# A change to a kernel

A Trainium2 kernel in raw Bass. Each change is traced through the code before it is run; then its result is given, and at the end why.

## The inputs

From the reference program:

~~~python
kernel_name = 'mk_lm_tower_d1_tok_ids768_r4_295233'
~~~

The reference program's inputs, by name, type and shape:

~~~text
x: int32 [32, 256]
mask_BS_i1_0: int32 [32, 256]
L0_tok_emb_word: float32 [8000, 192]
L0_tok_emb_pos: float32 [1024, 192]
L0_tok_emb_ln_s: float32 [192]
L0_tok_emb_ln_b: float32 [192]
L0_tok_Wq: float32 [4, 192, 192]
L0_tok_bq: float32 [4, 192]
L0_tok_Wk: float32 [4, 192, 192]
L0_tok_bk: float32 [4, 192]
L0_tok_Wv: float32 [4, 192, 192]
L0_tok_bv: float32 [4, 192]
L0_tok_Wo: float32 [4, 192, 192]
L0_tok_bo: float32 [4, 192]
L0_tok_ln1_s: float32 [4, 192]
L0_tok_ln1_b: float32 [4, 192]
L0_tok_W1: float32 [4, 192, 768]
L0_tok_b1: float32 [4, 768]
L0_tok_W2: float32 [4, 768, 192]
L0_tok_b2: float32 [4, 192]
L0_tok_ln2_s: float32 [4, 192]
L0_tok_ln2_b: float32 [4, 192]
L0_attn_W_attn: float32 [192, 576]
L0_attn_b_attn: float32 [576]
L0_attn_W_proj: float32 [192, 192]
L0_attn_b_proj: float32 [192]
L0_ffn_gate_weight: float32 [16, 192]
L0_ffn_Wg: float32 [16, 768, 192]
L0_ffn_Wu: float32 [16, 768, 192]
L0_ffn_Wd: float32 [16, 192, 768]
L0_ffn_Ws_g: float32 [384, 192]
L0_ffn_Ws_u: float32 [384, 192]
L0_ffn_Ws_d: float32 [192, 384]
~~~

## The kernel

This version passes the check below. Parts that the changes do not touch are left out, as marked.

~~~python
import numpy as np
import concourse.bass as bass
from concourse import mybir
from collections import namedtuple
from contextlib import ExitStack
F32 = mybir.dt.float32
BF16 = mybir.dt.bfloat16
I32 = mybir.dt.int32
ALU = mybir.AluOpType
ACT = mybir.ActivationFunctionType
AX = mybir.AxisListType.X
P = 128
D = 192
DC = 96
NH = 12
DH = 16
S = 256
W = 64
T = S // P
FF = 768
FC = FF // P
FS = 384
FSC = FS // P
E = 16
NST = 2
SLOTS = 6
STK = P
D64 = 64
SIG0 = D + D64
XROW = SIG0 + E
NEG_BAND = -1.0e30
NEG_KEY = -1.0e30
M_FLOOR = -4.0e9
SCALE = 0.25
ST = (0, 1)
BAND_COLS = [(0, 0, 192), (192, 64, 192)]
CAUSAL_Q = [(0, 0, 128), (128, 0, 256)]
CAUSAL_K = [(0, 0, 256), (256, 128, 128)]
SCOLS = 384
TOK_STACK_LINKS = 1
CAUSAL_STACK_LINKS = 11
MAX_LINKS = 2
TOK_BACK_LINKS = 6
MASK_LINKS = 1
FFN_LINKS = 3
CAUSAL_BACK_LINKS = 5
SCORE_LINKS = 1
NPAIR = 3
UP_BEGIN = (0, 1, 2)
# ... lines 50 to 55 stand in the diff
        m = np.zeros((P, SCOLS), np.float32)
        for t, (c, f0, w) in enumerate(ranges):
            part = (t * P + np.arange(P))[:, None]
            free = (f0 + np.arange(w))[None, :]
            m[:, c:c + w] = fn(part, free)
        return m
    band = lambda a, b: np.where(np.abs(a - b) <= W, 0.0, NEG_BAND)
    masks = np.stack([
        cols(BAND_COLS, band),
        cols(BAND_COLS, band),
        cols(CAUSAL_Q, lambda q, k: np.where(k <= q, 0.0, NEG_BAND)),
        cols(CAUSAL_K, lambda k, q: np.where(k <= q, 0.0, NEG_BAND)),
    ]).astype(np.float32)
    far = cols(BAND_COLS, lambda a, b: np.where((np.abs(a // W - b // W) <= 1) & (np.abs(a - b) > W), -NEG_BAND, 0.0))
    pad = np.zeros((P, T), np.float32)
    pad[:W, 0] = W
    pad[-W:, -1] = W
    inv = (1.0 / 10000.0 ** (np.arange(0, DH, 2, dtype=np.float32) / DH)).astype(np.float32)
    fr = np.arange(S, dtype=np.float32)[:, None] * inv[None, :]
    cos, sin = np.cos(fr).astype(np.float32), np.sin(fr).astype(np.float32)
    rope = np.zeros((P, T, 3, DH), np.float32)
    for t in range(T):
        rope[:, t, 0] = np.repeat(cos[t * P:(t + 1) * P], 2, axis=1)
        rope[:, t, 1, 0:8] = -sin[t * P:(t + 1) * P]
        rope[:, t, 2, 0:8] = sin[t * P:(t + 1) * P]
    return {"c_eye": np.eye(P, dtype=np.float32), "c_masks": masks, "c_far": np.concatenate([far, pad], 1).astype(np.float32), "c_rope": rope}
def select_constants(n, seg):
    r = np.arange(P)
    same = (r[:, None] // seg == r[None, :] // seg)
    before = same & (r[:, None] < r[None, :])
    nblk = n // seg // P
    tile = (np.arange(seg)[None, :] * nblk + np.arange(nblk)[:, None]).astype(np.float32)
    bits = (1 << np.arange(29, -1, -1)).astype(np.int32)
    return {
        "c_same": same.astype(np.float32), "c_before": before.astype(np.float32),
        "c_bits": np.broadcast_to(bits[None], (P, 30)).copy(),
        "c_iota": np.broadcast_to(np.arange(32, dtype=np.float32)[None], (P, 32)).copy(),
        "c_part": np.arange(P, dtype=np.float32)[:, None].copy(),
        "c_strip": (r[:, None] % 32 == np.arange(32)[None, :]).astype(np.float32),
        "c_tile": np.broadcast_to(tile.reshape(1, -1), (P, seg * nblk)).copy(),
    }
def wait_apart(eng, sem, value, held, held_value):
    eng.lower_val(value)
    eng.wait_ge(held, held_value)
    eng.wait_ge(sem, value)
class Semaphores:
    def __init__(self, nc):
        self.nc, self.all = nc, []
    def __call__(self, name):
        self.all.append(self.nc.alloc_semaphore(name))
        return self.all[-1]
    def lift(self, sems):
        for s in sems:
            self.nc.sync.sem_inc(s, 1)
        self.nc.all_engine_barrier()
    def close(self):
        self.nc.clear_and_free_semaphores(self.all)
        self.nc.all_engine_barrier()
        self.all = []
class Phase:
    def __init__(self, sems, counts, tag, lifted):
        self.n, self.lifted = counts, lifted
        self.sem = {k: [sems(f"{tag}_{k}{s}") for s in ST] for k in counts}
        sems.lift([x for k in lifted for x in self.sem[k]])
    def value(self, key, it, k=None):
        n = self.n[key]
        return it * n + ((n if k is None else k) + (key in self.lifted))
    def wait(self, eng, key, s, it, k=None):
        assert k != 0 or key in self.lifted, key
        eng.wait_ge(self.sem[key][s], self.value(key, it, k))
    def wait_apart(self, eng, key, s, it, k, held, held_value):
        wait_apart(eng, self.sem[key][s], self.value(key, it, k), held, held_value)
    def inc(self, ins, key, s):
        ins.then_inc(self.sem[key][s], 16 if key in ("h_in", "am_in", "h_st", "x_st", "y_st", "s_st", "xp", "mr", "mT", "r_in") else 1)
def build(nc, a, out, B, L, V):
    ctx = ExitStack()
    with ctx:
# ... lines 133 to 140 left out
        am_d = nc.dram_tensor("am_d", [B + NST, SCOLS], F32, kind="Internal").ap()
        ids_d = nc.dram_tensor("ids_d", [E, CAP], I32, kind="Internal").ap()
# ... lines 143 to 145 left out
def embed(nc, a, hbuf, am_d, B, V, HROWS):
# ... lines 147 to 151 left out
    MASK_LINKS = 15
    with ExitStack() as ctx:
        sb = lambda name, shape, dt: ctx.enter_context(nc.sbuf_tensor("emb_" + name, shape, dt))
# ... lines 155 to 178 left out
        def _(sp):
# ... lines 180 to 183 left out
            sp.wait_ge(chain, MASK_LINKS)
# ... lines 185 to 214 left out
        def _(dve):
# ... lines 216 to 238 left out
            assert n[0] == MASK_LINKS, n
# ... lines 240 to 270 left out
def tower(nc, a, hbuf, am_d, xs, sd, out, B, L):
# ... lines 272 to 275 left out
    with ExitStack() as ctx:
        sb = lambda name, shape, dt: ctx.enter_context(nc.sbuf_tensor(name, shape, dt))
        sbs = lambda name, shape, dt: [sb(f"{name}{s}", shape, dt) for s in ST]
        sem = Semaphores(nc)
        banks = [ctx.enter_context(nc.psum_tensor(f"banks{s}", [P, 4, 512], F32)) for s in ST]
        bank = [[banks[s][:, i, :] for i in range(4)] for s in ST]
        wqk = sb("wqk", [DC + 1, 2, 2 * D], F32)
        wv = sb("wv", [DC + 1, 2, D], F32)
        wo = sb("wo", [DC + 1, 2, D], F32)
        w1 = sb("w1", [P, 2, FF], F32)
        w2 = sb("w2", [P, FC, D], F32)
        vec = sb("vec", [P, 3 * D], F32)
        vec2 = sb("vec2", [P, 2 * D], F32)
        b1 = sb("b1", [P, FC], F32)
        L1S, L1B, B2 = (vec[:, i * D:(i + 1) * D] for i in range(3))
        L2S, L2B = (vec2[:, i * D:(i + 1) * D] for i in range(2))
        eye = sb("eye", [P, P], F32)
        eyeb = sb("eyeb", [P, P], BF16)
        maskf = sb("maskf", [P, 4, SCOLS], F32)
        maskb = sb("maskb", [P, 4, SCOLS], BF16)
        far = sb("far", [P, SCOLS + T], F32)
        rope = sb("rope", [P, T, 3, DH], F32)
        kb_i = sb("kb_i", [P, NT], I32)
        kb = sb("kb", [P, NT + T], F32)
        amc = sb("amc", [P, NT], F32)
        live = sb("live", [P, NT + T], F32)
        amp = sb("amp", [P, NT], F32)
        half = sb("half", [P, T], F32)
        hcur = sbs("hcur", [P, T, D], F32)
        hTa = sbs("hTa", [DC + 1, 2, S], F32)
        hT = sbs("hT", [DC + 1, 2, S], F32)
        nT = sbs("nT", [P, 2, S], F32)
        qk = sbs("qk", [P, T, 2, NH, DH], F32)
        rem = sbs("rem", [P, T, 2, NH, DH], F32)
        vaug = sbs("vaug", [P, T, NH, 32], F32)
        stack = sbs("stack", [P, T, 2, NH, STK], BF16)
        qkT = sbs("qkT", [P, 2 * NH, S], BF16)
        qT = [x[:, 0:NH, :] for x in qkT]
        kT = [x[:, NH:2 * NH, :] for x in qkT]
        oT = sbs("oT", [P, 3 * S], F32)
        mx = sbs("mx", [P, T, NH], F32)
        rows_of = lambda c: slice(0, DC + 1 - c)
        mrow = sbs("mrow", [P, T, P], BF16)
        mrT = sbs("mrT", [P, T, P], BF16)
        NPT = 8
        pT = sbs("pT", [P, NPT, SCOLS], F32)
        amb = sbs("amb", [P, SCOLS], F32)
        mseq = sbs("mseq", [P, SCOLS], BF16)
        den = sbs("den", [P, T, NH], F32)
        att = sbs("att", [P, T, D], F32)
        resid = sbs("resid", [P, T, D], F32)
        resid2 = sbs("resid2", [P, T, D], F32)
        h1 = sbs("h1", [P, T, D], F32)
        hout = sbs("hout", [P, T, D], F32)
        stt = sbs("stt", [P, T, 6], F32)
        mv = sbs("mv", [P, T, 2], F32)
        ve = sbs("ve", [P, T], F32)
        rstd = sbs("rstd", [P, T], F32)
        shift = sbs("shift", [P, T], F32)
        zero = sb("zero", [P, 1], F32)
        spare = sbs("spare", [P, 2], F32)
        gw = sb("gw", [P, 2, E], F32)
        xr = sbs("xr", [P, T, XROW], F32)
        sig = sbs("sig", [P, T, E], F32)
        sT = sbs("sT", [E, S], F32)
        w_qk, w_v, w_back, w_ffn = sem("w_qk"), sem("w_v"), sem("w_back"), sem("w_ffn")
        c_in, c_ok, kb_ok, half_ok = sem("c_in"), sem("c_ok"), sem("kb_ok"), sem("half_ok")
        common = dict(
            h_in=16, r_in=16, hT_ps=1, hT=1, qk_ps=2, v_ps=1, qk=2, v=1, stk=1, xp=32,
            qh=2, sc1=NH, mx=NH // 2, m=1, mr=16, mT=16, sc2=NH, p=NH, pv=NH, ot=1, otT_ps=2, att=1,
            aT_ps=1, aT=1, wo_ps=1, var1=1, rstd1=1, h1=1, h1T_ps=1, h1T=1)
# ... lines 347 to 353 stand in the diff
        flat_pT = lambda s: pT[s][:].rearrange("p a b -> p (a b)")
        def pe_transposes(src, dst):
            for c in range(2):
                for t in range(T):
                    last = nc.tensor.transpose(dst[0:DC, c * S + t * P:c * S + (t + 1) * P],
                                               src[:, t, c * DC:(c + 1) * DC], eye[:])
            return last
        def pe_hidden_T(ph, pe, G, F, causal):
            s = G.s
            if F:
                ph.wait(pe, "mx", F.s, F.it, 5)
            ph.wait(pe, "x0" if causal else "h_in", s, G.it)
            ph.inc(pe_transposes((h1 if causal else hcur)[s], bank[s][0]), "hT_ps", s)
        def pe_qk(ph, pe, G, F):
            s = G.s
            ph.wait(pe, "hT", s, G.it)
            if F:
                ph.wait(pe, "mx", F.s, F.it)
            if G.wqk is not None:
                pe.wait_ge(w_qk, G.wqk)
            for t in range(T):
                for c in range(2):
                    last = nc.tensor.matmul(bank[s][1 + t][:, 0:2 * D], hTa[s][rows_of(c), c, t * P:(t + 1) * P],
                                            wqk[rows_of(c), c, :], start=(c == 0), stop=(c == 1))
                ph.inc(last, "qk_ps", s)
        def pe_v(ph, pe, V):
            s = V.s
            dst = bank[s][0]
            if V.wv is not None:
                pe.wait_ge(w_v, V.wv)
            for t in range(T):
                for c in range(2):
                    last = nc.tensor.matmul(dst[:, t * D:(t + 1) * D], hTa[s][rows_of(c), c, t * P:(t + 1) * P],
                                            wv[rows_of(c), c, :], start=(c == 0), stop=(c == 1))
            ph.inc(last, "v_ps", s)
        def pe_mask(ph, dst, mask):
            part = lambda x: x[:, 0:SCOLS]
            if ph is not tok:
                part = lambda x: x[:, 0:SCOLS].rearrange("p (x c) -> p x c", c=P)[:, 0:3:2, :]
            nc.tensor.matmul(part(dst), eyeb[:], part(mask), start=True, stop=ph is not tok)
        def pe_scores1(ph, pe, F, K, h, masks, qcols, causal):
            s = F.s
            if h == 0:
                ph.wait(pe, "xp", s, F.it)
            if h == 0:
                ph.wait(pe, "v", s, F.it)
            if h == 0 and K:
                ph.wait(pe, "y" if causal else "r2", K.s, K.it, 0)
            if h == 1:
                ph.wait(pe, "h1T", s, F.it, 0)
# ... lines 404 to 414 stand in the diff
            if h == 1 and V:
                ph.wait(pe, "qk", V.s, V.it)
            if h == 0:
# ... lines 418 to 431 stand in the diff
            if g == 0:
                ph.wait(pe, "v", s, K.it)
            if g == 2 and ph is not tok:
                ph.wait(pe, "sT", s, K.it, 0)
            ph.wait(pe, "p", s, K.it, 4 * g + 4)
            dst = bank[s][2 + g // 2]
            at = (g % 2) * S
            (_, _, w0), (c1, f1, w1_) = kcols
            parts = [(0, 0, 0, w0), (1, c1, f1, w0 - f1), (1, c1 + w0 - f1, w0, f1 + w1_ - w0)]
            parts = [part for part in parts if part[3]]
            for n, (t, c0, f0, w) in enumerate(parts):
                for j in range(4):
                    last = nc.tensor.matmul(dst[32 * j:32 * j + 32, at + f0:at + f0 + w],
                                            vaug[s][:, t, 4 * g + j, :], pT[s][:, (4 * g + j) % NPT, c0:c0 + w],
                                            start=(n == 0), stop=(n == len(parts) - 1), tile_position=(0, 32 * j))
                    if n == len(parts) - 1:
                        ph.inc(last, "pv", s)
        def pe_output(ph, pe, K):
            s = K.s
            ph.wait(pe, "ot", s, K.it)
            for t in range(T):
                for g in range(3):
                    last = nc.tensor.transpose(bank[s][1 + t][:, g * P:(g + 1) * P],
                                               oT[s][:, g * S + t * P:g * S + (t + 1) * P], eye[:])
                ph.inc(last, "otT_ps", s)
        def pe_att_T(ph, pe, K):
            ph.wait(pe, "att", K.s, K.it)
            ph.inc(pe_transposes(att[K.s], bank[K.s][3]), "aT_ps", K.s)
        def pe_project(ph, pe, K):
            s = K.s
            ph.wait(pe, "aT", s, K.it)
            if K.wb is not None:
                pe.wait_ge(w_back, K.wb)
            for t in range(T):
                for c in range(2):
                    last = nc.tensor.matmul(bank[s][1][:, t * D:(t + 1) * D], hT[s][rows_of(c), c, t * P:(t + 1) * P],
                                            wo[rows_of(c), c, :], start=(c == 0), stop=(c == 1))
            ph.inc(last, "wo_ps", s)
        def pe_h1_T(ph, pe, K, src):
            s = K.s
            ph.wait(pe, "h1", s, K.it)
            for t in range(T):
                nc.tensor.transpose(bank[s][1][:, t * P:(t + 1) * P], src[s][:, t, 0:P], eye[:])
                last = nc.tensor.transpose(bank[s][1][:, S + t * P:S + (t + 1) * P], src[s][:, t, D64:D], eye[:])
            ph.inc(last, "h1T_ps", s)
        def up_bank(s, f):
            return (bank[s][0], bank[s][3], bank[1 - s][2], bank[s][1], bank[s][2], bank[1 - s][3])[f][:, 0:S]
        def up_cols(ph, f):
            at = f * P if ph is tok else (f % 2) * FS + (f // 2) * P
            return slice(at, at + P)
        def pe_up(ph, pe, B, G, F, steps):
            s = B.s
            if steps is UP_BEGIN:
                ph.wait(pe, "h1T", s, B.it)
            if steps is UP_BEGIN and ph is tok:
                pe.wait_ge(w_ffn, B.wf)
            if steps is UP_BEGIN and F:
                ph.wait(pe, "mx", F.s, F.it)
            if steps is UP_BEGIN and not F:
                ph.wait(pe, "r2" if ph is tok else "y", 1 - s, B.it, s)
            for f in steps:
                if f == 3 and G:
                    ph.wait(pe, "qk", G.s, G.it)
                if f == 5 and ph is not tok:
                    ph.wait(pe, "ex", s, B.it)
                nc.tensor.matmul(up_bank(s, f), w1[:, f % 2, up_cols(ph, f)], nT[s][:, f % 2, :], start=True, stop=False)
            for f in range(0, FC, 2) if steps is UP_REST else ():
                for i, rows in ((0, slice(D64, P)), (1, slice(0, D64))):
                    last = nc.tensor.matmul(up_bank(s, f + i), w1[rows, 1 - i, up_cols(ph, f + i)], nT[s][rows, 1 - i, :],
                                            start=False, stop=True)
                    ph.inc(last, "w1_ps" if ph is tok else "sh_ps", s)
        def pe_down(ph, pe, B, slices):
            s = B.s
            for f in slices:
                ph.wait(pe, "g", s, B.it, f + 1)
                for t in range(T):
                    last = nc.tensor.matmul(bank[1 - s][0][:, t * D:(t + 1) * D],
                                            flat_pT(s)[:, f * S + t * P:f * S + (t + 1) * P], w2[:, f, :],
                                            start=(f == 0 and t == 0), stop=(f == FC - 1), skip_group_check=True)
            if f == FC - 1:
                ph.inc(last, "w2_ps", s)
        def pe_logits(ph, pe, B):
            s = B.s
            ph.wait(pe, "h1T", s, B.it)
            for t in range(T):
                for c in range(2):
                    last = nc.tensor.matmul(bank[1 - s][3][:, t * E:(t + 1) * E], nT[s][:, c, t * P:(t + 1) * P], gw[:, c, :],
                                            start=(c == 0), stop=(c == 1))
            ph.inc(last, "lg_ps", s)
        def pe_scores_T(ph, pe, B):
# ... lines 522 to 524 left out
            for t in range(T):
                last = nc.tensor.transpose(bank[s][3][0:E, t * P:(t + 1) * P], xr[s][:, t, SIG0:XROW], eye[:])
            ph.inc(last, "sT_ps", s)
        def pe_shared_down(ph, pe, B, V):
# ... lines 529 to 531 left out
            for t in range(T):
                for f in range(FSC):
                    if t == 0:
                        ph.wait(pe, "sh", s, B.it, f + 1)
                    last = nc.tensor.matmul(bank[1 - s][0][:, t * D:(t + 1) * D],
# ... lines 537 to 539 left out
        def pe_scores(ph, pe, V, F, K):
            causal = ph is not tok
            qcols, kcols, masks = (CAUSAL_Q, CAUSAL_K, 2) if causal else (BAND_COLS, BAND_COLS, 0)
            for i in range(NH + LEAD):
                if F and i >= LEAD:
                    pe_scores1(ph, pe, F, K, i - LEAD, masks, qcols, causal)
                if K and i < NH:
                    pe_scores2(ph, pe, K, V, i, kcols)
                if K and i in PROD:
                    pe_products(ph, pe, K, PROD.index(i), kcols)
        def tensor_token(ph, pe, G, V, F, K, B):
# ... lines 551 to 560 left out
                pe_att_T(ph, pe, K)
            if B:
                pe_up(ph, pe, B, G, F, UP_BEGIN)
            if K:
                pe_project(ph, pe, K)
            if B:
                pe_up(ph, pe, B, G, F, UP_REST)
            if B and V:
                ph.wait(pe, "v", V.s, V.it)
            if B:
                pe_down(ph, pe, B, range(0, NPAIR))
            if K:
                pe_h1_T(ph, pe, K, h1)
            if B:
                pe_down(ph, pe, B, range(NPAIR, FC))
        def tensor_causal(ph, pe, G, V, F, K, B):
            pe_scores(ph, pe, V, F, K)
            if V:
                pe_v(ph, pe, V)
            if G:
                pe_hidden_T(ph, pe, G, F, True)
            if K:
                pe_output(ph, pe, K)
            if G:
                pe_qk(ph, pe, G, F)
            if K:
                pe_att_T(ph, pe, K)
            if B:
                pe_up(ph, pe, B, G, F, UP_BEGIN)
            if K:
                pe_project(ph, pe, K)
            if B:
                pe_logits(ph, pe, B)
                pe_up(ph, pe, B, G, F, UP_REST)
                pe_scores_T(ph, pe, B)
                pe_shared_down(ph, pe, B, V)
            if K:
                pe_h1_T(ph, pe, K, xr)
        def act_v(ph, act, V, K, causal):
            s = V.s
            ph.wait(act, "v_ps", s, V.it)
            if K:
                ph.wait(act, "pv", K.s, K.it)
            ph.inc(nc.scalar.copy(vaug[s][:, :, :, 0:DH],
                                  bank[s][0][:, 0:2 * D].rearrange("p (t h d) -> p t h d", t=T, h=NH)), "v", s)
        def act_top(ph, act, G):
            s = G.s
            ph.wait(act, "xp", s, G.it, 0)
            for t in range(T):
                ph.wait(act, "qk_ps", s, G.it, t + 1)
                ph.inc(nc.scalar.activation(stack[s][:, t].rearrange("p s h (m d) -> p (s h) m d", d=DH)[:, :, 0, :],
                                            bank[s][1 + t][:, 0:2 * D].rearrange("p (x d) -> p x d", d=DH), ACT.Copy,
                                            scale=live[:, bass.ds(G.pair * (NST * T) + s * T + t, 1)]), "qh", s)
        def act_qk(ph, act, G):
            s = G.s
            for t in range(T):
                ph.wait(act, "qk_ps", s, G.it, t + 1)
                ph.inc(nc.scalar.copy(qk[s][:, t].rearrange("p s h d -> p (s h d)"), bank[s][1 + t][:, 0:2 * D]), "qk", s)
        def act_probabilities(ph, act, K):
            s = K.s
            for h in range(NH):
                ph.wait(act, "sc2", s, K.it, h + 1)
# ... lines 623 to 628 stand in the diff
            ph.inc(nc.scalar.copy(oT[s][:, 2 * S:3 * S], bank[s][3][:, 0:S]), "ot", s)
        def act_hidden(ph, act, G):
            ph.wait(act, "hT_ps", G.s, G.it)
            ph.inc(nc.scalar.copy(hTa[G.s][0:DC], bank[G.s][0][0:DC, :]), "hT", G.s)
        def act_att(ph, act, K):
            ph.wait(act, "aT_ps", K.s, K.it)
            ph.inc(nc.scalar.copy(hT[K.s][0:DC], bank[K.s][3][0:DC, :]), "aT", K.s)
        def act_h1(ph, act, K):
            ph.wait(act, "h1T_ps", K.s, K.it)
            ph.inc(nc.scalar.copy(nT[K.s][:], bank[K.s][1][:]), "h1T", K.s)
        def act_norm(ph, act, K):
            s = K.s
            ph.wait(act, "x_st", s, K.it, 0)
            ph.wait(act, "nm", s, K.it)
            for dst, src in ((slice(0, D), slice(0, D)), (slice(D, SIG0), slice(P, D))):
                for t in range(T):
                    last = nc.scalar.activation(xr[s][:, t, dst], hout[s][:, t, src], ACT.Identity,
                                                bias=shift[s][:, t:t + 1], scale=rstd[s][:, t:t + 1])
            ph.inc(last, "h1", s)
        def table(ph, B, k, func):
            ph.inc(nc.scalar.activation(spare[B.s][:, k:k + 1], zero[:], func), "tb", B.s)
        def scalar_token(ph, act, G, V, F, K, B):
            if K:
                act_probabilities(ph, act, K)
            if G:
                act_hidden(ph, act, G)
            if V:
                act_v(ph, act, V, K, False)
            if G:
                act_top(ph, act, G)
            if K:
                act_att(ph, act, K)
            if B:
                s = B.s
                ph.wait(act, "tb", s, B.it, 0)
                table(ph, B, 0, ACT.Gelu)
                act.wait_ge(w_ffn, B.wf)
                for f in range(FC):
                    ph.wait(act, "w1_ps", s, B.it, f + 1)
                    ph.inc(nc.scalar.activation(flat_pT(s)[:, f * S:(f + 1) * S],
                                                up_bank(s, f), ACT.Gelu, bias=b1[:, f:f + 1]), "g", s)
                table(ph, B, 1, ACT.Exp)
            if K:
                act_h1(ph, act, K)
        def scalar_causal(ph, act, G, V, F, K, B):
            if K:
                act_probabilities(ph, act, K)
            if V:
                act_v(ph, act, V, K, True)
            if G:
                act_hidden(ph, act, G)
                act_qk(ph, act, G)
            if K:
                act_att(ph, act, K)
            if B:
                s = B.s
                ph.wait(act, "lg_ps", s, B.it)
                ph.inc(nc.scalar.activation(sig[s][:], bank[1 - s][3][:, 0:T * E].rearrange("p (t e) -> p t e", e=E),
                                            ACT.Exp, scale=-1.0), "ex", s)
                ph.wait(act, "tb", s, B.it, 0)
                table(ph, B, 0, ACT.Silu)
                for f in range(FSC):
# ... lines 691 to 694 left out
            if B:
                ph.wait(act, "sT_ps", s, B.it)
                ph.wait(act, "s_st", s, B.it, 0)
                ph.inc(nc.scalar.copy(sT[s][:], bank[s][3][0:E, 0:S]), "sT", s)
# ... lines 699 to 709 left out
            def inc(self, ins):
                self.k += 1
                ins.then_inc(self.ph.sem[self.key][self.s], 1)
            def wait(self):
                self.dve.wait_ge(self.ph.sem[self.key][self.s], self.base + self.k)
# ... lines 715 to 730 left out
        def norm_scale(ch, it, x, dst, key, done):
            s = ch.s
            ch.ph.wait(ch.dve, key, s, it)
            for t in range(T):
                last = nc.vector.tensor_scalar(dst[:, t, :], x[:, t, :], mv[s][:, t, 0:1],
# ... lines 736 to 751 left out
        def dve_rest(ph, dve, G):
            s = G.s
            for t in range(T):
                ph.wait(dve, "qh", s, G.it, t + 1)
                ph.inc(nc.vector.scalar_tensor_tensor(
                    rem[s][:, t].rearrange("p s h d -> p (s h) d"),
                    bank[s][1 + t][:, 0:2 * D].rearrange("p (x d) -> p x d", d=DH),
# ... lines 759 to 787 left out
        def dve_stack(ph, dve, F, cols):
# ... lines 789 to 793 left out
            for w, dst, src in ((0, 2, 0), (0, 4, 0), (0, 3, 1), (1, 3, 0), (1, 5, 0), (1, 2, 1)):
                nc.vector.tensor_copy(side(w)[:, :, :, dst], side(w)[:, :, :, src])
# ... lines 796 to 798 left out
        def dve_row_max(ph, dve, F, p, qcols):
# ... lines 800 to 802 left out
            if qcols is BAND_COLS:
                last = nc.vector.tensor_reduce(mx[s][:, :, at].rearrange("p t h -> p h t"),
                                               src[:, :, 0:SCOLS].rearrange("p h (t k) -> p h t k", t=T), AX, ALU.max)
            else:
                for t, (c0, _, w) in enumerate(qcols):
                    last = nc.vector.tensor_reduce(mx[s][:, t, at], src[:, :, c0:c0 + w], AX, ALU.max)
            ph.inc(last, "mx", s)
        def dve_maxima(ph, dve, ch, F):
            s = F.s
            ph.wait(dve, "mx", s, F.it)
            ch.inc(nc.vector.tensor_scalar(mx[s][:], mx[s][:], M_FLOOR, None, ALU.max))
            ch.link(lambda: nc.vector.tensor_copy(mrow[s][:, :, 0:NH], mx[s][:]))
            ch.wait()
            ph.inc(nc.vector.tensor_tensor(mrow[s][:, :, NH:2 * NH], mx[s][:], mrow[s][:, :, 0:NH], ALU.subtract), "m", s)
            ch.end()
        def o_tokens(s, t):
            return bank[s][1 + t][:, 0:SCOLS].rearrange("p (h d) -> p h d", d=32)
        def dve_sums(ph, dve, ch, K, am):
            s = K.s
            ph.wait(dve, "otT_ps", s, K.it)
            for t in range(T):
                if am is not None:
# ... lines 825 to 847 left out
        def vector_token(ph, dve, G, V, F, K, B):
# ... lines 849 to 857 left out
            if K:
                ph.wait(dve, "wo_ps", s, K.it)
                ph.wait(dve, "r_in", s, K.it)
                bc.inc(nc.vector.tensor_tensor(flat_tok(h1[s]), bank[s][1][:, 0:2 * D], flat_tok(resid[s]), ALU.add))
# ... lines 862 to 875 left out
            if B:
                b = B.s
                fc = Chain(ph, dve, B, "b2")
                ph.wait(dve, "w2_ps", b, B.it)
                ph.wait(dve, "hb2", b, B.it)
                ph.wait(dve, "h_st", b, B.it, 0)
                ph.inc(nc.vector.tensor_tensor(flat_tok(hout[b]), bank[1 - b][0][:, 0:2 * D], flat_tok(resid2[b]), ALU.add),
                       "r2", b)
            if V:
                dve_row_max(ph, dve, V, 0, BAND_COLS)
            if B:
                ph.wait(dve, "r2", b, B.it)
# ... lines 888 to 890 left out
            if B:
                norm_mean(fc)
                norm_var(fc, "var2", 1e-12)
# ... lines 894 to 900 left out
            if B:
                norm_finish(fc, B.it, hout[b], "rstd2", L2B, "h2")
# ... lines 903 to 907 left out
        def vector_causal(ph, dve, G, V, F, K, B):
# ... lines 909 to 914 left out
                        dve_stack(ph, dve, V, slice(NT, NT + T))
                    if p == 3:
                        input_norm_begin(ph, dve, F._replace(it=F.it + 1))
                    if p == 4:
                        input_norm_end(ph, dve, F._replace(it=F.it + 1))
                dve_maxima(ph, dve, Chain(ph, dve, F, "fl"), F)
            if K:
                s = K.s
                bc = Chain(ph, dve, K, "bl")
                dve_sums(ph, dve, bc, K, None)
                dve_divide(ph, dve, bc, K, False)
            if G:
                sc = Chain(ph, dve, G, "sl")
                for t in range(T):
                    ph.wait(dve, "qk", G.s, G.it, t + 1)
                    rotary(sc.link, G.s, t)
            if K:
                ph.wait(dve, "wo_ps", s, K.it)
                ph.wait(dve, "r_in", s, K.it)
                bc.inc(nc.vector.tensor_tensor(flat_tok(hout[s]), bank[s][1][:, 0:2 * D], flat_tok(resid[s]), ALU.add))
                bc.wait()
                norm_stats(bc, hout[s])
                norm_mean(bc)
                norm_var(bc, "var1", 1e-5)
                bc.end()
            if B:
                b = B.s
                gc = Chain(ph, dve, B, "b2")
                ph.wait(dve, "ex", b, B.it)
                gc.inc(nc.vector.tensor_scalar(sig[b][:], sig[b][:], 1.0, None, ALU.add))
                gc.wait()
                ph.inc(nc.vector.reciprocal(xr[b][:, :, SIG0:XROW], sig[b][:]), "sig", b)
                gc.end()
            if K:
                ph.wait(dve, "rstd1", s, K.it)
                ph.inc(nc.vector.scalar_tensor_tensor(shift[s][:], mv[s][:, :, 0], -1.0, rstd[s][:], ALU.mult, ALU.mult),
                       "nm", s)
            if B:
                for f in range(FSC):
                    ph.wait(dve, "sg", b, B.it, f + 1)
                    ph.wait(dve, "sh_ps", b, B.it, 2 * f + 2)
                    ph.inc(nc.vector.tensor_tensor(flat_pT(b)[:, (FSC + f) * S:(FSC + f + 1) * S],
                                                   flat_pT(b)[:, f * S:(f + 1) * S], up_bank(b, 2 * f + 1), ALU.mult),
                           "sh", b)
            if G:
                dve_split(ph, dve, sc, G)
            if B:
                ph.wait(dve, "dn_ps", b, B.it)
                ph.wait(dve, "y_st", b, B.it, 0)
                ph.inc(nc.vector.tensor_tensor(flat_tok(att[b]), bank[1 - b][0][:, 0:2 * D], flat_tok(hout[b]), ALU.add), "y", b)
        def input_rstd(ph, pool, s, it):
            ph.wait(pool, "var0", s, it)
            ph.inc(nc.gpsimd.tensor_tensor(rstd[s][:], ve[s][:], half[:], ALU.pow), "rstd0", s)
        def pool_rstd(ph, pool, turn, var, done):
            s = turn.s
            ph.wait(pool, var, s, turn.it)
            ph.inc(nc.gpsimd.tensor_tensor(rstd[s][:], ve[s][:], half[:], ALU.pow), done, s)
        def pool_masks(ph, pool, F):
            s = F.s
            mc = Chain(ph, pool, F, "ml")
            ph.wait(pool, "am_in", s, F.it)
            ph.wait(pool, "h1", s, F.it, 0)
            mc.inc(nc.gpsimd.tensor_tensor(amb[s][:], far[:, 0:SCOLS], amb[s][:], ALU.mult))
# ... lines 978 to 983 stand in the diff
            if K:
                s = K.s
                pool_rstd(ph, pool, K, "var1", "rstd1")
                pool.wait_ge(w_back, K.wb)
# ... lines 988 to 995 stand in the diff
            if K:
                pool_rstd(ph, pool, K, "var1", "rstd1")
        def sp_maxima(ph, sp, F, held, held_value):
            s = F.s
            ph.wait_apart(sp, "m", s, F.it, None, held, held_value)
            sp.wait_ge(held, held_value)
            ph.inc(sp.dma_start_transpose(mrT[s][:], mrow[s][:].rearrange("p t c -> p (t c)")), "mr", s)
            ph.wait_apart(sp, "mr", s, F.it, None, held, held_value)
            sp.wait_ge(held, held_value)
            ph.inc(sp.dma_start(qkT[s][DC + 1:DC + 3, 0:NH, :], mrT[s][0:2 * NH].rearrange("p t c -> p (t c)")), "mT", s)
        def turn(s, it, pair, layer):
            return Turn(s, it, pair, (layer + 1) * 16, (layer + 1) * 16, (layer + 1) * 32, (layer + 1) * 64)
        def token_layers(eng, half_of):
            half_of(tok, eng, turn(0, 0, 0, 0), None, None, None, None)
            half_of(tok, eng, turn(1, 0, 0, 0), turn(0, 0, 0, 0), None, None, None)
            half_of(tok, eng, turn(0, 1, 1, 0), turn(1, 0, 0, 0), turn(0, 0, 0, 0), None, None)
            half_of(tok, eng, turn(1, 1, 1, 0), turn(0, 1, 1, 0), turn(1, 0, 0, 0), turn(0, 0, 0, 0), None)
            with eng.Fori(0, L - 1) as l:
                token_layer(eng, half_of, l, False)
            token_layer(eng, half_of, L - 1, True)
        def token_layer(eng, half_of, l, last):
            with eng.Fori(0, PAIRS - 2) as i:
                it = l * PAIRS + i
                half_of(tok, eng, turn(0, it + 2, i + 2, l), turn(1, it + 1, i + 1, l), turn(0, it + 1, i + 1, l),
                        turn(1, it, i, l), turn(0, it, i, l))
                half_of(tok, eng, turn(1, it + 2, i + 2, l), turn(0, it + 2, i + 2, l), turn(1, it + 1, i + 1, l),
                        turn(0, it + 1, i + 1, l), turn(1, it, i, l))
            n, it = PAIRS - 2, l * PAIRS + (PAIRS - 2)
            new = lambda s, it, pair: None if last else turn(s, it, pair, l + 1)
            half_of(tok, eng, new(0, it + 2, 0), turn(1, it + 1, n + 1, l), turn(0, it + 1, n + 1, l), turn(1, it, n, l),
                    turn(0, it, n, l))
            half_of(tok, eng, new(1, it + 2, 0), new(0, it + 2, 0), turn(1, it + 1, n + 1, l), turn(0, it + 1, n + 1, l),
                    turn(1, it, n, l))
            half_of(tok, eng, new(0, it + 3, 1), new(1, it + 2, 0), new(0, it + 2, 0), turn(1, it + 1, n + 1, l),
                    turn(0, it + 1, n + 1, l))
            half_of(tok, eng, new(1, it + 3, 1), new(0, it + 3, 1), new(1, it + 2, 0), new(0, it + 2, 0),
                    turn(1, it + 1, n + 1, l))
        def causal_layer(eng, half_of, ph):
            seq = lambda s, i: Turn(s, i, i, None, None, None, None)
            half_of(ph, eng, seq(0, 0), None, None, None, None)
            half_of(ph, eng, seq(1, 0), seq(0, 0), None, None, None)
            half_of(ph, eng, seq(0, 1), seq(1, 0), seq(0, 0), None, None)
            half_of(ph, eng, seq(1, 1), seq(0, 1), seq(1, 0), seq(0, 0), None)
            with eng.Fori(0, PAIRS - 2) as i:
                half_of(ph, eng, seq(0, i + 2), seq(1, i + 1), seq(0, i + 1), seq(1, i), seq(0, i))
                half_of(ph, eng, seq(1, i + 2), seq(0, i + 2), seq(1, i + 1), seq(0, i + 1), seq(1, i))
            n = PAIRS - 1
            half_of(ph, eng, None, seq(1, n), seq(0, n), seq(1, n - 1), seq(0, n - 1))
            half_of(ph, eng, None, None, seq(1, n), seq(0, n), seq(1, n - 1))
            half_of(ph, eng, None, None, None, seq(1, n), seq(0, n))
            half_of(ph, eng, None, None, None, None, seq(1, n))
        def setup_dve(dve):
            dve.wait_ge(c_in, 16 * 7)
            nc.vector.tensor_copy(eyeb[:], eye[:]).then_inc(c_ok, 1)
            nc.vector.tensor_copy(maskb[:], maskf[:]).then_inc(c_ok, 1)
            nc.vector.memset(kb[:, NT:], 0.0).then_inc(c_ok, 1)
            nc.vector.tensor_scalar(kb[:, 0:NT], kb_i[:], 0, -NEG_KEY, ALU.is_gt, ALU.mult).then_inc(kb_ok, 1)
            nc.vector.memset(live[:, NT:], 1.0)
            nc.vector.tensor_scalar(live[:, 0:NT], amc[:], -1.0, 1.0, ALU.mult, ALU.add)
            nc.vector.tensor_tensor(amp[:].rearrange("p (b t) -> p b t", t=T), amc[:].rearrange("p (b t) -> p b t", t=T),
                                    far[:, SCOLS:].unsqueeze(1).to_broadcast([P, NT // T, T]), ALU.mult)
            dve.wait_ge(kb_ok, 1)
# ... lines 1058 to 1075 left out
        with nc.Block() as block:
            @block.sync
            def _(sp):
                sp.dma_start(eye[:], a["c_eye"]).then_inc(c_in, 16)
                sp.dma_start(maskf[:], a["c_masks"].rearrange("m p c -> p m c")).then_inc(c_in, 16)
# ... lines 1081 to 1090 left out
                def load_am(pair, s):
                    tok.inc(sp.dma_start(amb[s][:], am_d[bass.ds(pair * NST + s, 1), :].to_broadcast([P, SCOLS])), "am_in", s)
# ... lines 1093 to 1111 left out
                def load_masks(F):
                    tok.wait_apart(sp, "ms", F.s, F.it, None, c_in, 112)
                    load_am(F.pair + 1, F.s)
                def store(B):
                    s = B.s
                    tok.wait_apart(sp, "h2", s, B.it, None, c_in, 112)
# ... lines 1118 to 1126 left out
                def load_ffn(l):
                    for dst, key in ((w1, "w1"), (w2, "w2")):
                        sp.dma_start(dst[:], a[key][bass.ds(l, 1)].rearrange("o p c n -> (o p) c n")).then_inc(w_ffn, 16)
# ... lines 1130 to 1145 left out
                def layer(l, last):
# ... lines 1147 to 1160 left out
                    def next_back():
                        tok.wait_apart(sp, "hb2", 1, it + 1, None, c_in, 112)
# ... lines 1163 to 1193 left out
                for s in ST:
# ... lines 1195 to 1197 left out
                    sp.wait_ge(tok.sem["am_in"][s], 16 * (NIT + 1))
# ... lines 1199 to 1219 left out
        car = Phase(sem, dict(
            common, tb=2, x0=1, var0=1, rstd0=1, lg_ps=1, ex=1, sig=1, sh_ps=FC, sg=3, sh=3, sT_ps=1, sT=1,
            dn_ps=1, y=1, x_st=16, s_st=16, y_st=16, nl=2, nm=1, sl=CAUSAL_STACK_LINKS, fl=MAX_LINKS, bl=CAUSAL_BACK_LINKS,
            b2=SCORE_LINKS), "c",
            ("h1", "h1T", "y", "sT", "s_st", "x_st", "y_st", "xp", "tb"))
# ... lines 1225 to 1289 left out
def route(nc, a, xs, sd, ids_d, out, N, CAP):
# ... lines 1291 to 1299 left out
    with ExitStack() as ctx:
# ... lines 1301 to 1304 left out
        before = sel("before", [P, P], F32)
# ... lines 1306 to 1331 left out
        sb = lambda name, shape, dt: ctx.enter_context(nc.sbuf_tensor("exp_" + name, shape, dt))
# ... lines 1333 to 1335 left out
        wd = [sb(f"wd{u}", [P, FC, D], F32) for u in U]
# ... lines 1337 to 1339 left out
        hid = sb("hid", [P, NHALF, FC, HALF], F32)
# ... lines 1341 to 1343 left out
        ps_g = [ctx.enter_context(nc.psum_tensor(f"ps_g{i}", [P, 512], F32)) for i in range(2)]
        ps_u = [ctx.enter_context(nc.psum_tensor(f"ps_u{i}", [P, 512], F32)) for i in range(2)]
# ... lines 1346 to 1354 left out
        NF = NHALF * FC
# ... lines 1356 to 1368 left out
        def _(sp):
            sp.dma_start(sc[:], sd.rearrange("e (s n) -> (e s) n", n=LEN)).then_inc(tab_in, 16)
            for dst, key in ((same, "c_same"), (before, "c_before"), (bits, "c_bits"), (iota, "c_iota"),
                             (partc, "c_part"), (tilec, "c_tile"), (strip, "c_strip")):
                sp.dma_start(dst[:], a[key]).then_inc(tab_in, 16)
            sp.dma_start(eye[:], a["c_eye"]).then_inc(eye_in, 16)
            def weights(e, u):
                one = bass.ds(e, 1)
                for dst, key in ((wg, "ewg"), (wu, "ewu"), (wd, "ewd")):
                    sp.dma_start(dst[u][:], a[key][one].rearrange("o p c n -> (o p) c n")).then_inc(w_in[u], 16)
            def keep_ids(j, u):
                sp.wait_ge(idi_ok[u], j + 2)
                dst = ids_d[bass.ds(j * 2 + u, 1), :].rearrange("o (h l) -> (o h) l", l=32)
                sp.dma_start(dst, ids_i[u][:]).then_inc(ids_st[u], 16)
# ... lines 1383 to 1427 left out
        def _(act):
            def read_xT(e):
                for k in range(1, NX, 2):
                    act.wait_ge(xT_ps, e * NX + k + 1)
                    nc.scalar.copy(xT[:, :, k * 2 * P:(k + 1) * 2 * P], ps_x[k % 2][:].rearrange("p (c n) -> p c n", c=2)
# ... lines 1433 to 1447 left out
        def _(dve):
# ... lines 1449 to 1530 left out
            def read_xT(e, listed=None):
                for k in range(0, NX, 2):
# ... lines 1533 to 1535 left out
                    if k == 0 and listed is not None:
                        read_ids(*listed)
            def hidden(e):
                for k in range(NF):
                    dve.wait_ge(sg_ok, e * NF + k + 2)
                    dve.wait_ge(u_ps, e * NF + k + 1)
                    nc.vector.tensor_tensor(hid[:, k // FC, k % FC, :], sg[k % 2][:], ps_u[k % 2][:], ALU.mult
                                            ).then_inc(hid_ok, 1)
            def weigh(e, u, table=None):
                for k in range(NX):
# ... lines 1546 to 1551 left out
                    if table is not None:
# ... lines 1553 to 1583 left out
        def _(pe):
# ... lines 1585 to 1608 left out
            def transposes(i, u, listed=None):
                e = i * 2 + u
                pe.wait_ge(g_in[u], i * (16 * G) + 16 * G)
                for k in range(NX):
                    if k == 2 and listed is not None:
# ... lines 1614 to 1622 left out
            def gate_up(i, u):
# ... lines 1624 to 1627 left out
                def piece(n, c, top, start, stop):
                    k = n // 2
                    n0, f = (k // FC) * HALF, k % FC
# ... lines 1631 to 1634 left out
                    w, dst = ((wu, ps_u) if n % 2 else (wg, ps_g))
                    rows = slice(0, D64) if top else slice(D64, P)
                    last = nc.tensor.matmul(dst[k % 2][:], w[u][rows, c, f * P:(f + 1) * P],
# ... lines 1638 to 1668 left out
            def down(i, u, listed=True):
# ... lines 1670 to 1673 left out
                for k in range(NX):
                    pe.wait_ge(y_ok, e * NX + max(k, 1))
                    for j in range(2):
                        g = 2 * k + j
                        n0, o = g * P // HALF, g * P % HALF
                        for f in range(FC):
                            last = nc.tensor.matmul(ps_y[k % 2][:, j * D:(j + 1) * D], hid[:, n0, f, o:o + P],
                                                    wd[u][:, f, :], start=(f == 0), stop=(f == FC - 1))
# ... lines 1682 to 1701 left out
def kernel(**inputs):
# ... lines 1703 to 1705 left out
    tok = {k[len("L0_tok_"):]: v for k, v in g.items() if k.startswith("L0_tok_")}
    B = g["x"].shape[0]
    L = tok["Wq"].shape[0]
    V = tok["emb_word"].shape[0]
# ... lines 1710 to 1721 left out
    b1 = np.concatenate([tok["b1"], z((1, FF))]).reshape(L + 1, FC, P)
# ... lines 1723 to 1744 left out
~~~

## The check

Each version is built for the chip and then run in the instruction-level simulator with its race detector on. The run must end, and the outputs must be finite and agree with the reference within bounds. A version can fail by a data race, a semaphore race, a deadlock, NaN or inf, wrong values, a read of memory that it has not written, or a refusal by the build. The simulator fills memory that was never written with NaN and refuses most reads of bytes that still belong to an earlier tile.

## Change 1, to the kernel above

~~~diff
--- before.py
+++ after.py
@@ -50,6 +50,8 @@
 UP_REST = (3, 4, 5)
 Turn = namedtuple("Turn", "s it pair wqk wv wb wf")
 PROD = (6, 10, 13)
+MASKED_1 = ()
+MASKED_2 = (7, 8, 11)
 LEAD = 2
 def constants():
     def cols(ranges, fn):
@@ -347,7 +349,7 @@
         ctx.callback(sem.close)
         layer_sems = Semaphores(nc)
         tok = Phase(layer_sems, dict(
-            common, tb=2, am_in=16, ms=1, ml=MASK_LINKS, hb2=1, w1_ps=FC, g=FC, w2_ps=1, r2=1, var2=1, rstd2=1, h2=1,
+            common, tb=2, am_in=16, ms=1, m2=len(MASKED_2), ml=MASK_LINKS, hb2=1, w1_ps=FC, g=FC, w2_ps=1, r2=1, var2=1, rstd2=1, h2=1,
             h_st=16, sl=TOK_STACK_LINKS, fl=MAX_LINKS, bl=TOK_BACK_LINKS, b2=FFN_LINKS), "t",
             ("h1", "h1T", "r2", "h_st", "xp", "tb"))
         flat_tok = lambda x: x[:].rearrange("p t d -> p (t d)")
@@ -404,11 +406,15 @@
             if h >= 4 and h % 2 == 0:
                 ph.wait(pe, "mx", s, F.it, h // 2 - 1)
             dst = bank[s][h % 4]
-            pe_mask(ph, dst, maskb[:, masks, :])
+            written = ph is tok and h in MASKED_1
+            if written:
+                ph.wait(pe, "m1", s, F.it, MASKED_1.index(h) + 1)
+            else:
+                pe_mask(ph, dst, maskb[:, masks, :])
             for t, (c0, f0, w) in enumerate(qcols):
                 last = nc.tensor.matmul(dst[:, c0:c0 + w], qT[s][:, h, t * P:(t + 1) * P],
                                         kT[s][:, h, f0:f0 + w], start=False,
-                                        stop=(t == T - 1), skip_group_check=ph is not tok)
+                                        stop=(t == T - 1), skip_group_check=ph is not tok or written)
             ph.inc(last, "sc1", s)
         def pe_scores2(ph, pe, K, V, h, kcols):
             s = K.s
@@ -418,14 +424,18 @@
                 ph.wait(pe, "mT", s, K.it)
             if h == 0 and ph is tok:
                 ph.wait(pe, "ms", s, K.it)
-            if h >= 2:
+            written = ph is tok and h in MASKED_2
+            dst = bank[s][h % 2]
+            if written:
+                ph.wait(pe, "m2", s, K.it, MASKED_2.index(h) + 1)
+            elif h >= 2:
                 ph.wait(pe, "p", s, K.it, h - 1)
-            dst = bank[s][h % 2]
-            pe_mask(ph, dst, mseq[s] if ph is tok else maskb[:, 3, :])
+            if not written:
+                pe_mask(ph, dst, mseq[s] if ph is tok else maskb[:, 3, :])
             for t, (c0, f0, w) in enumerate(kcols):
                 last = nc.tensor.matmul(dst[:, c0:c0 + w], kT[s][:, h, t * P:(t + 1) * P],
                                         qT[s][:, h, f0:f0 + w], start=False,
-                                        stop=(t == T - 1), skip_group_check=ph is not tok)
+                                        stop=(t == T - 1), skip_group_check=ph is not tok or written)
             ph.inc(last, "sc2", s)
         def pe_products(ph, pe, K, g, kcols):
             s = K.s
@@ -623,6 +633,10 @@
                 if h >= NPT:
                     ph.wait(act, "pv", s, K.it, h - NPT + 1)
                 ph.inc(nc.scalar.activation(pT[s][:, h % NPT, :], bank[s][h % 2][:, 0:SCOLS], ACT.Exp, scale=SCALE), "p", s)
+                for later in MASKED_2 if ph is tok and h in PROD else ():
+                    if h < later <= h + 2:
+                        ph.wait(act, "p", s, K.it, later - 1)
+                        ph.inc(nc.scalar.copy(bank[s][later % 2][:, 0:SCOLS], mseq[s][:]), "m2", s)
             ph.wait(act, "pv", s, K.it, 8)
             nc.scalar.copy(oT[s][:, 0:2 * S], bank[s][2][:])
             ph.wait(act, "pv", s, K.it)
@@ -978,6 +992,9 @@
             mc.wait()
             ph.inc(nc.gpsimd.tensor_tensor(mseq[s][:], maskf[:, 1, :], amb[s][:], ALU.add), "ms", s)
             mc.end()
+        def pool_write_mask(ph, pool, V, h):
+            ph.wait(pool, "mx", V.s, V.it, h // 2 - 1)
+            ph.inc(nc.gpsimd.tensor_copy(bank[V.s][h % 4][:, 0:SCOLS], maskf[:, 0, :]), "m1", V.s)
         def pool_token(ph, pool, G, V, F, K, B):
             if F:
                 pool_masks(ph, pool, F)
@@ -988,8 +1005,12 @@
                 ph.wait(pool, "h1", s, K.it)
                 ph.inc(nc.gpsimd.tensor_tensor(resid2[s][:], h1[s][:], B2.unsqueeze(1).to_broadcast([P, T, D]), ALU.add),
                        "hb2", s)
+            for h in MASKED_1[0:2] if V else ():
+                pool_write_mask(ph, pool, V, h)
             if B:
                 pool_rstd(ph, pool, B, "var2", "rstd2")
+            for h in MASKED_1[2:] if V else ():
+                pool_write_mask(ph, pool, V, h)
         def pool_causal(ph, pool, G, V, F, K, B):
             if F:
                 input_rstd(ph, pool, F.s, F.it + 1)
~~~

### Trace

1. The diff, hunk by hunk.
- Constants: `MASKED_1 = ()`, `MASKED_2 = (7, 8, 11)`.
- `tok` gains the key `m2` with count 3: two more semaphores, not lifted.
- `pe_scores1`: a `written` branch on `m1`, and the group check skipped when written.
- `pe_scores2`: heads in `MASKED_2` wait on `m2`, not on `p`, and drop their mask matmul. Banks `bank[s][h % 2]`.
- `act_probabilities`: after heads in `PROD`, ScalarE copies `mseq[s]` into `bank[s][later % 2][:, 0:384]` and increments `m2`.
- `pool_write_mask` is defined, with two loops over slices of `MASKED_1`.

2. `m1` is no key of the printed `tok` dict, and a GpSimd write to PSUM would be refused by the build. Is either reached? `h in MASKED_1` is false for every h, so `ph.wait(pe, "m1", ...)` never runs. `MASKED_1[0:2]` and `MASKED_1[2:]` are both empty, so `pool_write_mask` emits nothing. In `pe_scores1`, `written` is False: `pe_mask` runs as before and `skip_group_check` keeps its old value.

3. Which copies does ScalarE issue? `for later in MASKED_2 if ph is tok and h in PROD else ()`, guarded by `h < later <= h + 2`.
- h=6: later 7 and 8.
- h=10: later 11.
- h=13 lies outside `range(NH)`.
That is three increments per turn in the order 7, 8, 11, equal to `len(MASKED_2)`. PE waits for `it*3 + 1`, `+2`, `+3` from `MASKED_2.index(h) + 1`. The turn it=0 waits 1, 2, 3; it=1 waits 4, 5, 6; a last turn it=n waits 3n+1 to 3n+3. The key is absent from the DMA list in `inc`, so each step is 1. Each stage has its own semaphore, with ScalarE as the only incrementer. The `car` phase has no `m2`, but both uses test `ph is tok`.

4. Can a copy overwrite scores that are still needed?
- Later 7 writes bank 1, last filled by head 5. ScalarE waited for `sc2` 6 before the exponential of head 5, and the new wait is `p` at `later - 1` = 6, so that read has completed.
- Later 8 writes bank 0, last used by head 6. `p` 7 is the increment of the exponential just issued, so this waits for its completion.
- Later 11 writes bank 1, last used by head 9; `p` 10 covers heads 0 to 9.
All reads of the old scores are complete, by semaphore and not by queue order alone.

5. Can PE be writing those banks during the copy? In `pe_scores`, i=6 issues scores2(6) into bank 0, and its `sc2` 7 was awaited before the exponential of head 6. The next writer of bank 1 is head 7, held by `m2` 1; the next of bank 0 is head 8, held by `m2` 2. Head 9 waits for `p` 8, which follows the exponential of head 7. Head 10 waits for `p` 9, and head 11 for `m2` 3. `pe_products` at i=6 and i=10 writes `bank[s][2 + g // 2]`, banks 2 and 3. `pe_scores1` works on F, whose stage differs from K's: turn(0, it+1) against turn(1, it). So none of them meets ScalarE in one bank. The down-projection into `bank[1 - s][0]` is issued after the scores loop, behind head 11 and the `ot` wait.

6. The removed `p` waits: head 7 lost `p` 6, head 8 `p` 7, head 11 `p` 10. Each is implied by `m2`, since ScalarE makes exactly that wait before the copy. Products wait on `p` themselves with `4 * g + 4`, and pT is only read by PE, so no reuse of pT hung on the lost waits.

7. Is there a cycle? ScalarE, after head 6, waits only on its own `p` 6 and `p` 7, both from instructions already issued. PE then passes head 7 and head 8. The exponential of head 8 needs `pv` 1; products g=0 was issued at i=6, before head 7, and needs `p` 4. Heads 9 and 10 need `pv` 2 and 3, from the same group of four. At i=10 PE runs scores2(10), then products g=1 on `p` 8, then head 11 on `m2` 3. ScalarE reaches that copy after head 10, whose `sc2` 11 precedes all of this. Group g=2, at i=13, needs `p` 12, which needs `sc2` 12. No cycle. Where K is None, neither engine touches `m2`.

8. Do matmuls with `start=False` add onto data that ScalarE wrote? The Trainium skill's PSUM page warns that ScalarE writes neither set nor clear the written bits, so a seed survives only where the bit is already set. Bank 1 before head 7: head 5 is not masked, and `pe_mask` wrote columns 0:384 on 128 partitions with `start=True`, setting all those bits. Bank 0 before head 8: head 6, same. Bank 1 before head 11: head 9, not in `MASKED_2`, same. No `start=True` matmul falls between in those banks. The score matmuls cover 0:192 and 192:384 (`BAND_COLS`), within the set columns. `stop` on the earlier head changes no bits. The adds therefore land on the mask. Had 9 been masked too, the bits from head 7's accumulation would still stand; the question does not arise.

9. Are the values equal? Formerly `eyeb` times `mseq[s]`, an identity matmul of bf16 values accumulated in fp32; now a copy of the same bf16 tile widened to fp32. Same numbers, then the same two products. The operands are SBUF bf16 [128, 384] in and PSUM fp32 out, a 4-byte write, legal for ScalarE. The group check is skipped for `written` heads, while the group of the earlier head ended with `stop=(t == T - 1)`.

10. `mseq[s]` has a new reader. Is it written before, and not overwritten during, the copy? PE at h=0 waits `ms` for K.it, then increments `sc2` 1, which ScalarE awaits long before head 6: ordered through PE. The next writer is `pool_masks`, which waits `h1` with k=0, meaning all of the previous turn's `h1` on that stage. `h1` on VectorE follows `wo_ps`, which follows on PE the wait for `m2` 3. So every copy completes before the overwrite.

11. Cost in resources: no SBUF growth, and two semaphores, bringing `tok` to about 96 of the 256 on the core, of which some are reserved. Lowering of `it*3 + k` in the dynamic loops is done by the builder; the printed lines show no limit that it meets.

12. Weighing: no fault was found. The riskiest access is ScalarE's write of the mask into `bank[s][later % 2]` between two heads. It is closed on one side by `ph.wait(act, "p", s, K.it, later - 1)` and on the other by PE's `m2` wait, and its accumulation rests on the bits that heads 5, 6 and 9 set. The remaining doubt is the simulator's group bookkeeping and register use. The forecast is a pass.

Verdict before the run: it passes the check (chance of passing: 88 in 100).

### Result

The version passed the check.

## Why change 1 passed

A near version was refused by the build:

~~~text
ValueError: I-1656 (InstTensorCopy): outs[0], tensor 'banks0', is in PSUM, which the Pool engine (nc.gpsimd) cannot read or write, and the compiler refuses it. Issue this instruction on nc.vector or nc.scalar, or give it a tensor in SBUF
  line 1227, in _: token_layers(pool, pool_token)
  line 1030, in token_layers: half_of(tok, eng, turn(1, 0, 0, 0), turn(0, 0, 0, 0), None, None, None)
  line 1008, in pool_token: pool_write_mask(ph, pool, V, h)
  line 996, in pool_write_mask: ph.inc(nc.gpsimd.tensor_copy(bank[V.s][h % 4][:, 0:SCOLS], maskf[:, 0, :]), "m1", V.s)
~~~

From that version to this one:

~~~diff
--- before.py
+++ after.py
@@ -51,5 +51,5 @@
 Turn = namedtuple("Turn", "s it pair wqk wv wb wf")
 PROD = (6, 10, 13)
-MASKED_1 = (5, 7, 9, 11)
+MASKED_1 = ()
 MASKED_2 = (7, 8, 11)
 LEAD = 2
@@ -350,5 +350,5 @@
         layer_sems = Semaphores(nc)
         tok = Phase(layer_sems, dict(
-            common, tb=2, am_in=16, ms=1, m1=len(MASKED_1), m2=len(MASKED_2), ml=MASK_LINKS, hb2=1, w1_ps=FC, g=FC, w2_ps=1, r2=1, var2=1, rstd2=1, h2=1,
+            common, tb=2, am_in=16, ms=1, m2=len(MASKED_2), ml=MASK_LINKS, hb2=1, w1_ps=FC, g=FC, w2_ps=1, r2=1, var2=1, rstd2=1, h2=1,
             h_st=16, sl=TOK_STACK_LINKS, fl=MAX_LINKS, bl=TOK_BACK_LINKS, b2=FFN_LINKS), "t",
             ("h1", "h1T", "r2", "h_st", "xp", "tb"))
@@ -636,4 +636,5 @@
                 for later in MASKED_2 if ph is tok and h in PROD else ():
                     if h < later <= h + 2:
+                        ph.wait(act, "p", s, K.it, later - 1)
                         ph.inc(nc.scalar.copy(bank[s][later % 2][:, 0:SCOLS], mseq[s][:]), "m2", s)
             ph.wait(act, "pv", s, K.it, 8)
~~~

The near version had `MASKED_1 = (5, 7, 9, 11)`, so `pool_token` called `pool_write_mask`, and `nc.gpsimd.tensor_copy` wrote `banks0`. The build refused I-1656 because Pool cannot read or write PSUM. That rule is in the message and on the PSUM skill page, so the chip is bound by it too. With `MASKED_1 = ()` both Pool loops are empty, and every first-pass head keeps `pe_mask`.

The masks still written by an engine come from ScalarE, which may write 4-byte elements to PSUM. The place most easily broken is bank reuse. Mask 7 goes into bank 1 and mask 8 into bank 0, after the exponentials of heads 5 and 6 have read them; mask 11 goes into bank 1 after head 9. The added `ph.wait(act, "p", s, K.it, later - 1)` waits for counts 6, 7 and 10, and PE waits on `m2` before adding. By the skill page, ScalarE leaves the written bits alone. The `start=True` masks of heads 5, 6 and 9 set them over 0:384, so `start=False` accumulates.

The near version also lacked that `p` wait. The build stopped at the Pool write, so its message says nothing about the missing wait; what would follow without it is not run.

The trace in hindsight. The forecast was right. Step 2 decided the build question: empty slices emit no Pool access to PSUM. Steps 4, 5 and 8 closed bank reuse and the written bits. Recounted: `p` 6, 7, 10; three `m2` increments per turn; 48 keys times two stages give 96 semaphores.

Step 6 is false in "pT is only read by PE": `vector_causal` also reads `flat_pT(b)` on VectorE. That is the causal phase, where `m2` is unused. Step 5 is false in "banks 2 and 3": at i=6 and i=10 the groups are g=0 and g=1, and `2 + g // 2` gives bank 2 for both; bank 3 is written by g=2 at i=13. Its conclusion stands, since neither is bank 0 or 1. Step 5 also did not cover `pe_v`, which writes `bank[s][0]` of K's stage; its token call lies in left-out lines.

The pass settles step 12's doubts about group bookkeeping and registers for the build and simulator only.

To carry over. When a change moves a PSUM seed from a matmul to another engine, check that the engine may write PSUM, that every earlier reader of the bank has completed, and that an earlier matmul has left the written bits set over all the seeded columns.
